# A change to a kernel

A Trainium2 kernel in raw Bass. Each change is traced through the code before it is run; then its result is given, and at the end why.

## The inputs

The reference program's inputs, by name, type and shape:

~~~text
L0_attn_x: float32 [2, 1024, 128]
L0_attn_Wqkv: float32 [128, 384]
L0_attn_Wo: float32 [128, 128]
L0_ffn_sg: float32 [352, 128]
L0_ffn_su: float32 [352, 128]
L0_ffn_sd: float32 [128, 352]
L0_ffn_rg: float32 [7, 352, 128]
L0_ffn_ru: float32 [7, 352, 128]
L0_ffn_rd: float32 [7, 128, 352]
L0_ffn_wr: float32 [7, 128]
L0_ffn_rb: float32 [7]
L1_attn_ln_gamma: float32 [128]
L1_attn_ln_beta: float32 [128]
L1_attn_W_qkv: float32 [384, 128]
L1_attn_b_qkv: float32 [384]
L1_attn_W_out: float32 [128, 128]
L1_attn_b_out: float32 [128]
L1_ffn_wq: float32 [128, 128]
L1_ffn_wk: float32 [128, 128]
L1_ffn_wv: float32 [128, 128]
L1_ffn_wp: float32 [128, 128]
L1_ffn_wo: float32 [128, 128]
L1_ffn_ln1_g: float32 [128]
L1_ffn_ln1_b: float32 [128]
L1_ffn_ln2_g: float32 [128]
L1_ffn_ln2_b: float32 [128]
L1_ffn_sel_w: float32 [128, 32]
L1_ffn_keys: float32 [32, 128, 128]
L1_ffn_values: float32 [32, 128, 128]
~~~

## The kernel

This version passes the check below. Parts that the changes do not touch are left out, as marked.

~~~python
from contextlib import ExitStack, contextmanager
import numpy as np
import concourse.bass as bass
from concourse import mybir
from concourse.alu_op_type import AluOpType as ALU
F32 = mybir.dt.float32
F32R = mybir.dt.float32r
BF16 = mybir.dt.bfloat16
ACT = mybir.ActivationFunctionType
AX = mybir.AxisListType
P = 128
NB, L = 2, 1024
H, DH = 16, 8
NH = NB * H
TT = NB * L // P
GT, GW = 4, 512
# ... lines 17 to 19 left out
SCALE = DH ** -0.5
KR = 32
MROW = 24
TERMS = 3
Q_PARTS, K_PARTS = (0, 0, 1), (0, 1, 0)
VC = 32
NE0, FI = 8, 352
FCH = [(0, 128), (128, 128), (256, 96)]
NE1 = 32
SLOTS = 4
def tables():
    t = np.arange(L, dtype=np.float32)
    inv = (1.0 / 10000.0 ** (np.arange(0, DH, 2, dtype=np.float32) / DH)).astype(np.float32)
    ang = (t[:, None] * inv[None, :]).astype(np.float32)
    ang = np.tile(np.concatenate([ang, ang], 1), (1, H)).T.astype(np.float64)
    sign = np.where(np.arange(P) % DH < DH // 2, -1.0, 1.0)[:, None]
# ... lines 36 to 41 left out
class Steps:
    def __init__(self, eng, sem):
        self.eng, self.sem, self.base, self.k, self.i, self.per = eng, sem, 0, 0, None, 0
    def now(self):
        return self.base + self.k if self.i is None else self.base + self.i * self.per + self.k
    def __call__(self, ins):
        ins.then_inc(self.sem, 1)
        self.k += 1
    def settle(self):
        self.eng.wait_ge(self.sem, self.now())
# ... lines 52 to 59 left out
def two_layers(nc, A, out):
    with ExitStack() as ctx:
        def sb(name, shape, dt=F32):
            return ctx.enter_context(nc.sbuf_tensor(name, shape, dt))
        def two(name, shape):
            with nc.sbuf_tensor(name + "_r", shape, F32R) as rounded:
                pass
            return sb(name, shape), rounded
        def sem(name):
            return ctx.enter_context(nc.semaphore(name))
        PS = ctx.enter_context(nc.psum_tensor("PS", [P, 8, GW], F32))
        def bank(b, dt=F32):
            return PS[:, b, :] if dt == F32 else PS[:, b, :].bitcast(dt)
# ... lines 73 to 78 left out
        X = sb("X", [P, TT, P])
        SRC = sb("SRC", [P, TT, P])
        XT = sb("XT", [P, TT * P])
        ident = sb("ident", [P, P])
        w_qkv = sb("w_qkv", [P, 3, 5 * P])
        w_out = sb("w_out", [P, 3, P])
        rope, rope_r = two("rope", [P, 2, L])
        rel = sb("rel", [P, 2, L])
        cols = sb("cols", [P, 8])
        rows = sb("rows", [P, 3, P])
        w_rt0 = sb("w_rt0", [P, 8])
        w_rt1 = sb("w_rt1", [P, NE1])
        Qs, Qs_r = two("Qs", [P, SLOTS, L])
        Ks, Ks_r = two("Ks", [P, SLOTS, L])
        Vt, Vt_r = two("Vt", [P, NH, QT, DH])
        Va = sb("Va", [P, SLOTS, QT, VC])
        M = sb("M", [P, SLOTS, QT])
        MT = sb("MT", [QT, SLOTS, P], F32R)
        PR, PR_r = two("PR", [P, 4, L])
        Ob = sb("Ob", [P, 2, 256])
        Ws, Ws_r = two("Ws", [KR, SLOTS, 2 * P])
        Ah = sb("Ah", [P, 2, L], F32R)
        Al = sb("Al", [P, 2, L], F32R)
        Eh = sb("Eh", [P, L], F32R)
        El = sb("El", [P, L], F32R)
        BIG, BIG_r = two("BIG", [P, 2 * QT * 4 * P])
        wp32 = BIG[:, 0:2 * P]
        Ahs = [Ah[:, 0, :], Ah[:, 1, :], BIG_r[:, 0:L], BIG_r[:, 2 * L:3 * L]]
        Als = [Al[:, 0, :], Al[:, 1, :], BIG_r[:, L:2 * L], BIG_r[:, 3 * L:4 * L]]
        wpp = BIG_r[:, 1024:1024 + 4 * P].rearrange("p (j f) -> p j f", j=2)
        st = sb("st", [P, GT, 6])
        mv = sb("mv", [P, GT, 2])
        sd = sb("sd", [P, 2, GT])
        xn = sb("xn", [P, GT, P])
        xTs = sb("xTs", [P, GW])
        qk = sb("qk", [P, 2, GW])
# ... lines 115 to 121 stand in the diff
        lg, lg2 = (BIG[:, k * 1024:k * 1024 + TT * (NE1 + 8)].rearrange("p (t x) -> p t x", t=TT) for k in range(2))
        gate = BIG[:, 2048:2048 + TT * NE1].rearrange("p (t x) -> p t x", t=TT)
        GTs = BIG[0:NE1, 4096:4096 + TT * P]
        m8 = sb("m8", [P, TT, 8])
        rp = sb("rp", [P, TT, 8])
        sm = sb("sm", [P, 2, TT])
        nil = sb("nil", [P, 1])
        gb = [Qs[:].rearrange("p s t -> p (s t)")[:, k * TT * P:(k + 1) * TT * P] for k in range(2)] + \
            [Ks[:].rearrange("p s t -> p (s t)")[:, TT * P:2 * TT * P]]
        wg = Ks[:].rearrange("p s t -> p (s t)")[:, 0:4 * FI].rearrange("p (s a f) -> p s a f", s=2, a=2)
        wd = Ks[:].rearrange("p s t -> p (s t)")[:, 4 * FI:4 * FI + 6 * P].rearrange("p (s c f) -> p s c f", s=2, c=3)
        h0 = BIG[:, 0:3 * GW].rearrange("p (c t) -> p c t", c=3)
        h0p = BIG_r[:, 3 * GW:15 * GW].rearrange("p (r a c t) -> p r a c t", r=2, a=2, c=3)
        sg = SRC[:].rearrange("p t d -> p (t d)")[:, 0:3 * GW].rearrange("p (c t) -> p c t", c=3)
        xw = rt
        xwp = [t[:].rearrange("p (a t) -> p a t", a=2) for t in (Eh, El)]
        wgp = [t.rearrange("p (r k f) -> p r k f", r=2, k=2) for t in (
            PR_r[:, 2:4, :].rearrange("p a t -> p (a t)")[:, 0:4 * FI],
            Vt_r[:].rearrange("p n k d -> p (n k d)")[:, 0:4 * FI])]
        wdp = rope_r[:].rearrange("p a t -> p (a t)")[:, 0:12 * P]\
            .rearrange("p (a r c f) -> p a r c f", a=2, r=2, c=3)
        we = Ks[:].rearrange("p s t -> p (s t)")[:, 0:4 * P].rearrange("p (s a f) -> p s a f", s=2, a=2)
        XTh, XTl = (t[:].rearrange("p a t -> p (a t)") for t in (Ah, Al))
        wsp = PR_r[:, 2:4, :].rearrange("p a (s k r f) -> p (a s) k r f", s=2, k=2, r=2)
        hf, hhi, hlo = (t[:, 4 * k * GW:4 * (k + 1) * GW].rearrange("p (a t) -> p a t", a=4)
                        for k, t in enumerate((BIG, BIG_r, BIG_r)))
        acc = PR[:].rearrange("p a (b t) -> p (a b) t", b=2)[:, 0:NG, :]
        x_in = [sem(f"x_in{g}") for g in range(NG)]
        w_in, rope_in, c_in = map(sem, "w_in rope_in c_in".split())
        stage = {e: sem(f"stage_{e}") for e in ("sp", "act", "pool", "pe", "dve")}
        own_dve, own_pool, own_act = sem("own_dve"), sem("own_pool"), sem("own_act")
        rs_in, rs_ok, rs_out, src_ok, xadd_ok = map(sem, "rs_in rs_ok rs_out src_ok xadd_ok".split())
# ... lines 154 to 161 stand in the diff
        w_out_ok = sem("w_out_ok")
        wp_in, table_in, table_split, wsplit = map(sem, "wp_in table_in table_split wsplit".split())
        qk_in = [sem(f"qk_in{s}") for s in range(SLOTS)]
        m_in = [sem(f"m_in{s}") for s in range(SLOTS)]
        o_out = [sem(f"o_out{s}") for s in range(2)]
        v_ready, s_done, max_done, mt_done, mt_copied = map(
            sem, "v_ready s_done max_done mt_done mt_copied".split())
        st_done, exp_done, pv_done, o_copied = map(
            sem, "st_done exp_done pv_done o_copied".split())
        pad_in, khi_ok, qhi_ok = map(sem, "pad_in khi_ok qhi_ok".split())
        ws_in = [sem(f"ws_in{s}") for s in range(SLOTS)]
        prep_ps, prep_mul, prep_add, prep_hi, prep_split = map(
            sem, "prep_ps prep_mul prep_add prep_hi prep_split".split())
        ew_in = [sem(f"ew_in{s}") for s in range(2)]
        gb_in = [sem(f"gb_in{s}") for s in range(3)]
        gt_ok_a, gt_out, hlo_ok_d = map(sem, "gt_ok_a gt_out hlo_ok_d".split())
        acc_zero = sem("acc_zero")
        g_ps, u_ps, xw_ok, sg_ok, h_ok, dn_ok, acc_ok = map(
            sem, "g_ps u_ps xw_ok sg_ok h_ok dn_ok acc_ok".split())
        whi_ok = sem("whi_ok")
        w0_ok, xhi_ok, xlo_ok, hi_ok, lo_ok = map(sem, "w0_ok xhi_ok xlo_ok hi_ok lo_ok".split())
        key_ps, hf_ok, hhi_ok, hlo_ok, wsp_ok, val_ok = map(
            sem, "key_ps hf_ok hhi_ok hlo_ok wsp_ok val_ok".split())
        y_out = sem("y_out")
        block = ctx.enter_context(nc.Block())
        N_CONST = 7
        def meet(eng, me, k):
            if k not in MEETINGS:
                return
            k = MEETINGS.index(k) + 1
# ... lines 192 to 207 left out
        def _(e):
# ... lines 209 to 213 left out
                    e.dma_start(ident[:], A["ident"]).then_inc(w_in, 16)
                    e.dma_start(w_qkv[:, 0, :], A["w_qkv"][:, 0, :]).then_inc(w_in, 16)
            e.dma_start(rope[:], A["rope"]).then_inc(rope_in, 16)
            for d, src, w in ((q_stack, 0, L), (k_stack, 1, L), (w_stack, 0, 2 * P)):
                e.dma_start(d[:, MROW:KR, :], A["pad"][src:src + 1, :, 0:w].broadcast_to([NH, KR - MROW, w]))\
                    .then_inc(pad_in, 16)
            loads = [(w_qkv[:, 1:3, :], A["w_qkv"][:, 1:3, :]), (w_out[:], A["w_out"]), (cols[:], A["cols"]),
                     (rows[:], A["rows"]), (rel[:], A["rel"][:, 1:3, :]), (w_rt0[:], A["w_rt0"]), (w_rt1[:], A["w_rt1"])]
            for dst, src in loads:
                e.dma_start(dst, src).then_inc(c_in, 16)
            assert len(loads) == N_CONST
            def q_out(a, g):
                b, half = g // 2, g % 2
                if a == 0:
                    e.wait_ge(split_q, g + 1)
                else:
# ... lines 230 to 236 stand in the diff
                    e.wait_ge(split_k, g + 1)
                else:
# ... lines 239 to 245 stand in the diff
            def sums_out(k, b):
                e.wait_ge(rs_ok, NB * k + b + 1)
                e.dma_start(r_dram[b].rearrange("h g (a q) -> (h g) a q", a=2), rs[:, b, :]).then_inc(rs_out, 16)
                e.wait_ge(rs_out, 16 * (NB * k + b + 1))
            def attention_in(k, b, half):
                u = 4 * k + 2 * b + half
                e.wait_ge(atn_ok, max(0, u - 1))
                heads = o_dram[H * b:H * b + H]
                for n in range(2):
                    g, q = 2 * half + n, slice(n * 256, (n + 1) * 256)
                    e.dma_start(atu[:, half, 0, q], heads[:, g, 0:DH, :]).then_inc(at_in[half], 16)
                    e.dma_start(atu[:, half, 1, q], r_dram[b, :, g, :].unsqueeze(1).broadcast_to([H, DH, 256]))\
                        .then_inc(at_in[half], 16)
            def load_qk(n, s):
                for to, of in ((Qs_r, q_stack), (Ks_r, k_stack)):
                    for r in range(4):
# ... lines 262 to 266 left out
            def attention(a):
# ... lines 268 to 297 left out
                for half in range(2):
                    attention_in(a, 0, half)
# ... lines 300 to 311 left out
            def gates_out(k):
                for g in range(NG):
# ... lines 314 to 317 left out
                    e.dma_start(g_dram[:, g * GW:(g + 1) * GW], GTs[:, g * GW:(g + 1) * GW]).then_inc(gt_out, 16)
# ... lines 319 to 336 left out
            QKV = [0, 2, 3]
            def front(f):
# ... lines 339 to 341 left out
                if f == 3:
                    e.dma_start(PR[:, 3, :], A["rel"][:, 0, :]).then_inc(table_in, 16)
                    e.wait_ge(wsplit, 1)
                    for b in range(NB):
                        for c in range(TERMS):
                            e.dma_start(w_stack[b * H:(b + 1) * H, c * DH:(c + 1) * DH, :],
                                        wpp[:, K_PARTS[c], :].bitcast(F32)).then_inc(w_out_ok, 16)
                if f in (1, 4):
                    for s in range(2):
                        load_expert(f // 4, s, s)
                if k is not None:
                    sums_out(k, 1)
                for g in range(NG):
                    if k is not None and g < 2:
                        attention_in(k, 1, g)
                    if f not in QKV:
# ... lines 358 to 365 stand in the diff
                            load_rel(0, 0)
                        else:
                            load_qk(0, 0)
                    q_out(a, g)
                    k_out(a, g)
                    if g == 2:
                        for n in range(1, 3):
                            if f == 3:
                                load_rel(n, n)
# ... lines 375 to 382 stand in the diff
            plan = [lambda: front(0), lambda: attention(0), lambda: front(1), lambda: experts(0), lambda: front(2),
                    attention1, lambda: front(3), lambda: attention(2), lambda: front(4), lambda: experts(1)]
            for k, run in enumerate(plan):
                run()
                meet(e, "sp", k + 1)
            o_t = out.rearrange("(t p) d -> p t d", p=P)
            for g in range(NG):
                e.wait_ge(xres, 4 + g + 1)
                e.dma_start(o_t[:, GT * g:GT * g + GT, :], X[:, GT * g:GT * g + GT, :]).then_inc(y_out, 16)
            e.wait_ge(y_out, 16 * NG)
        @block.tensor
        def _(e):
            start(e, "pe")
            e.wait_ge(w_in, 16 * 2)
            def products_read(n):
                e.wait_ge(qin_ok, n)
                e.wait_ge(kin_ok, n)
                e.wait_ge(v_ok, n)
            def transpose(dst, src):
                return e.transpose(dst, src, ident[:])
            def front(f):
                a = {1: 0, 3: 1, 4: 2}.get(f)
                a2 = {0: 0, 2: 1, 3: 2}.get(f)
# ... lines 406 to 421 left out
                for g in range(NG):
# ... lines 423 to 430 left out
                    if a2 is not None:
                        products_read(4 * a2 + g)
                        for w, bk in ((2, 3), (3, 4), (0, 1), (1, 2)):
                            if f == 0 or w % 2 == 0:
                                e.matmul(bank(bk), w_qkv[:, a2, w * P:(w + 1) * P], xTs[:], start=True, stop=True)\
                                    .then_inc(proj_ok, 1)
                        for t in range(GT):
                            m = e.matmul(PS[:, 5, t * P:(t + 1) * P], xTs[:, t * P:(t + 1) * P],
                                         w_qkv[:, a2, 4 * P:5 * P], start=True, stop=True)
                        m.then_inc(proj_ok, 1)
# ... lines 441 to 446 left out
                if a2 is None:
# ... lines 448 to 450 left out
            def attention(a):
                HB = NH * a
                def scores(n, s, qt):
                    e.wait_ge(max_done, 8 * (HB + n) + qt + 1)
                    for kh in range(2):
                        rows_ = slice((2 + kh) * KR, (3 + kh) * KR)
                        m = e.matmul(bank(2 + 2 * (qt % 2) + kh), Qs_r[rows_, s, qt * P:(qt + 1) * P],
                                     Ks_r[rows_, s, kh * GW:(kh + 1) * GW], start=True, stop=True)
# ... lines 459 to 463 left out
                def turned(n, s, x):
# ... lines 465 to 472 left out
                    e.matmul(bank(RING[(x if x < 4 else x + 1) % 3]), Ks_r[rows_, s, kt * P:(kt + 1) * P],
                             Qs_r[rows_, s, qh * GW:(qh + 1) * GW], start=True, stop=True).then_inc(st_done, 1)
# ... lines 475 to 525 left out
            def relative_attention():
                HB = 2 * NH
                def prep(n, s, p, block):
# ... lines 529 to 534 left out
                    e.matmul(bank(7), Ws_r[:, s, (p % 2) * P:(p % 2 + 1) * P],
                             Qs_r[0:KR, s, (p // 2) * GW:(p // 2 + 1) * GW], start=True, stop=True)\
                        .then_inc(prep_ps, 1)
                def stack_scores(n, s, qt, bk=2):
                    e.wait_ge(max_done, 2 + 8 * (HB + n) + qt - (2 if isinstance(n, int) and n < 2 else 0))
                    for kh in range(2):
                        rows_ = slice((2 + kh) * KR, (3 + kh) * KR)
                        e.matmul(bank(bk + kh), Qs_r[rows_, s, qt * P:(qt + 1) * P],
                                 Ks_r[rows_, s, kh * GW:(kh + 1) * GW], start=True, stop=False)
                def scores(n, s, qt, bk=2):
                    if qt % 4 == 0:
                        e.wait_ge(prep_split, 2 * n + qt // 4 + 1)
                    for kh in range(2):
                        m = e.matmul(bank(bk + kh), Ahs[s][:, qt * P:(qt + 1) * P], Eh[:, kh * GW:(kh + 1) * GW],
                                     start=False, stop=True)
                    m.then_inc(s_done, 1)
                def stack_turned(n, s, kt):
                    for qh in range(2):
                        e.wait_ge(exp_done, 2 + 16 * (HB + n) + 2 * (kt - 2) + qh + 1)
                        rows_ = slice(qh * KR, (qh + 1) * KR)
                        e.matmul(bank(TURN[kt % 2][qh]), Ks_r[rows_, s, kt * P:(kt + 1) * P],
                                 Qs_r[rows_, s, qh * GW:(qh + 1) * GW], start=True, stop=False)
                def turned(n, s, kt):
                    for qh in range(2):
                        for k, (a_part, e_part) in enumerate(((Ahs, El), (Als, Eh), (Ahs, Eh))):
                            m = e.matmul(bank(TURN[kt % 2][qh]), e_part[:, kt * P:(kt + 1) * P],
                                         a_part[s][:, qh * GW:(qh + 1) * GW], start=False, stop=(k == 2))
# ... lines 562 to 600 left out
                for n in range(2):
                    for half in range(2):
                        for p in range(2 * half, 2 * half + 2):
# ... lines 604 to 606 left out
                        for qt in range(4 * half, 4 * half + 4):
# ... lines 608 to 618 left out
            def zero_acc(k):
                e.wait_ge(acc_zero, k + 1)
                for b in range(4, 8):
                    e.matmul(bank(b), acc[:, 0, 0:P], acc[:, 0, :], start=True, stop=True, skip_group_check=True)
# ... lines 623 to 627 left out
            def experts0():
                zero_acc(0)
                x_parts = (XTh, XTl)
                def down(v, par, tg, c):
                    lo, w = FCH[c]
                    e.wait_ge(lo_ok, 3 * v + c + 1)
                    m = three(bank(4 + tg), [wdp[0:w, par, r, c, :] for r in range(2)],
# ... lines 635 to 637 left out
                def up(place, par, tg, c, k):
                    lo, w = FCH[c]
                    h = [xwp[r][:, tg % 2, :] for r in range(2)] if k else \
                        [x_parts[r][:, tg * GW:(tg + 1) * GW] for r in range(2)]
                    three(PS[0:w, (6 * tg + place) % 4, :], [wgp[par][:, r, k, lo:lo + w] for r in range(2)], h, True)\
# ... lines 643 to 678 left out
            def experts1():
                zero_acc(1)
                def values(s, tg):
                    three(bank(4 + tg), [wsp[:, s, 1, r, :] for r in range(2)], (hhi[:, tg, :], hlo[:, tg, :]), False)\
# ... lines 683 to 688 left out
                def unit(i, s, tg):
# ... lines 690 to 699 left out
                    cols_ = slice(tg * GW, (tg + 1) * GW)
                    three(bank(tg), [wsp[:, s, 0, r, :] for r in range(2)],
# ... lines 702 to 731 left out
        def _(e):
# ... lines 733 to 738 left out
            def layernorm(src, dst, before, done):
# ... lines 740 to 751 left out
                for t in range(GT):
                    ins = e.tensor_scalar(dst[:, t, :], src[:, t, :], mv[:, t, 0:1], sd[:, 1, t:t + 1],
                                          ALU.subtract, ALU.mult)
# ... lines 755 to 758 left out
            def front(f):
                a = {1: 0, 3: 1, 4: 2}.get(f)
                a2 = {0: 0, 2: 1, 3: 2}.get(f)
                def heads_in(g):
                    if a is None or g >= NG:
                        return
                    half = g % 2
                    e.wait_ge(at_in[half], 16 * 4 * (2 * a + g // 2 + 1))
                    e.tensor_tensor(atn[:, half, :], atu[:, half, 0, :], atu[:, half, 1, :], ALU.mult)\
# ... lines 768 to 795 left out
                for g in range(NG):
# ... lines 797 to 799 left out
                    if a2 is not None:
                        project(f, a2, g)
                if a2 is None:
                    route(f)
            def project(f, a2, g):
                b, half = g // 2, g % 2
                pr = 5 * g if f == 0 else 20 + 12 * (a2 - 1) + 3 * g
                tok = slice(half * GW, (half + 1) * GW)
                k_in = kin[g % 2]
                if f == 0:
                    e.wait_ge(split_k, 4 * a2 + max(0, g - 1))
                    e.wait_ge(rope_in, 16)
                    e.wait_ge(proj_ok, pr + 2)
                    own(e.tensor_tensor(rt[:, 0, :], bank(3), rope[:, 0, tok], ALU.mult))
                    own(e.tensor_tensor(rt[:, 1, :], bank(4), rope[:, 1, tok], ALU.mult))
                    own.settle()
                    e.tensor_tensor(k_in, rt[:, 0, :], rt[:, 1, :], ALU.add).then_inc(kin_ok, 1)
                    e.wait_ge(kin_ok, 4 * a2 + g + 1)
                    e.wait_ge(proj_ok, pr + 4)
                    e.wait_ge(split_q, g)
                    own(e.tensor_tensor(rt[:, 0, :], bank(1), rope[:, 0, tok], ALU.mult))
                    own(e.tensor_tensor(rt[:, 1, :], bank(2), rope[:, 1, tok], ALU.mult))
                    own.settle()
                    e.tensor_tensor(qk[:, 0, :], rt[:, 0, :], rt[:, 1, :], ALU.add).then_inc(qin_ok, 1)
                if f == 2:
                    e.wait_ge(proj_ok, pr + 3)
                    for t in range(GT):
                        m = e.tensor_tensor(Vt[:, H * b:H * b + H, half * GT + t, :],
                                            PS[:, 5, t * P:(t + 1) * P].rearrange("p (h d) -> p h d", h=H),
                                            rows[:, 0, :].rearrange("p (h d) -> p h d", h=H), ALU.add)
                        if t < GT - 1:
                            own(m)
# ... lines 832 to 844 stand in the diff
                        e.scalar_tensor_tensor(lo, bank(1), SCALE, hi, ALU.mult, ALU.subtract).then_inc(qin_ok, 1)
                own.settle()
                if g + 1 == NG:
                    e.wait_ge(v_ok, 4 * (a2 + 1))
            def route(f):
                m = f == 4
                ne, top = (NE1, 4) if m else (NE0 - 1, 2)
                own(e.memset(lg[:], -1.0))
                own(e.memset(rp[:], -1.0))
                own(e.memset(gate[:], 0.0))
                own.settle()
                own(e.memset(gate[:, :, 0:1], 1.0))
                own.settle()
                e.wait_ge(lgt_ok, NG * (1 + m))
                ps = PS[:, 7, :].rearrange("p (t x) -> p t x", t=TT)[:, :, 0:ne]
                val = lg[:, :, 0:ne]
                def each(v, k=ne):
                    return v.unsqueeze(2).broadcast_to([P, TT, k])
                if not m:
# ... lines 864 to 868 left out
                    e.tensor_tensor(val, lg2[:, :, 0:ne], each(sm[:, 0, :]), ALU.subtract).then_inc(ex_in, 1)
# ... lines 870 to 893 left out
                own(e.tensor_tensor(g0, val, lg2[:, :, 0:ne], ALU.subtract))
# ... lines 895 to 903 left out
                for g in range(0, NG, 2):
                    e.wait_ge(gtp_ok, NG * m + g + 1)
                    e.tensor_copy(GTs[:, g * GW:(g + 1) * GW], PS[0:NE1, g, :]).then_inc(gt_ok, 1)
# ... lines 907 to 921 left out
            def relative_attention():
                HB = 2 * NH
                def prep(n, s, p):
                    e.wait_ge(prep_ps, 4 * n + p + 1)
                    e.wait_ge(prep_add, 2 * n + p // 2)
                    e.tensor_tensor(tA[:, p % 2, :], bank(7), rel[:, p % 2, (p // 2) * GW:(p // 2 + 1) * GW],
# ... lines 928 to 940 left out
                for n in range(2):
                    for half in range(2):
                        for p in range(2 * half, 2 * half + 2):
                            prep(n + 1, n + 1, p)
                        for qt in range(4 * half, 4 * half + 4):
# ... lines 946 to 954 left out
            def experts0():
                zero_acc()
                def weights(x, par):
                    e.wait_ge(whi_ok, x + 1)
                    own(e.tensor_tensor(wgp[par][:, 1], wg[:, par], wgp[par][:, 0].bitcast(F32), ALU.subtract))
                    e.tensor_tensor(wdp[:, par, 1], wd[:, par], wdp[:, par, 0].bitcast(F32), ALU.subtract)\
                        .then_inc(w0_ok, 1)
                def gated(v, x, par, tg, k):
# ... lines 963 to 965 left out
                    e.tensor_tensor(xw[:, tg % 2, :], XT[:, tg * GW:(tg + 1) * GW], gb[par][:, tg * GW:(tg + 1) * GW],
                                    ALU.mult).then_inc(xw_ok, 1)
                def unit(x, par, tg, k, last):
# ... lines 969 to 974 left out
                    for c, (lo, w) in enumerate(FCH):
# ... lines 976 to 992 left out
            def experts1():
                e.memset(acc[:, 0, :], 0.0).then_inc(acc_zero, 1)
                def low(x, tg):
                    e.wait_ge(hhi_ok, NG * x + tg + 1)
                    e.tensor_tensor(hlo[:, tg, :], bank(tg), hhi[:, tg, :].bitcast(F32), ALU.subtract)\
                        .then_inc(hlo_ok_d, 1)
                def unit(x, tg):
                    slot, load = (x % 3, 4 + x // 3 + 1) if x % 3 < 2 else (2, x // 3 + 1)
                    gate_ = gb[slot][:, tg * GW:(tg + 1) * GW]
# ... lines 1002 to 1004 left out
                    if tg < 2:
                        if x > 0:
                            e.wait_ge(hlo_ok, 2 * (x - 1) + tg + 1)
                        e.scalar_tensor_tensor(hf[:, tg, :], bank(tg), 0.0, gate_, ALU.max, ALU.mult).then_inc(hf_ok, 1)
                    else:
                        e.scalar_tensor_tensor(bank(tg), bank(tg), 0.0, gate_, ALU.max, ALU.mult).then_inc(hf_ok, 1)
# ... lines 1011 to 1018 left out
            def back(k):
                e.wait_ge([dn_ok, val_ok][k], NG * [NE0, NE1][k])
                for g in range(NG):
                    e.tensor_copy(acc[:, g, :], bank(4 + g)).then_inc(acc_ok, 1)
            def back_in(k, g):
                e.wait_ge(wo_ok, [4, 16][k] + g + 1)
                xg = X[:, GT * g:GT * g + GT, :].rearrange("p t d -> p (t d)")
                e.tensor_tensor(xg, xg, bank(BACK[g]), ALU.add).then_inc(xres, 1)
                e.wait_ge(xres, 4 * k + g + 1)
# ... lines 1028 to 1030 left out
            def front3():
# ... lines 1032 to 1034 left out
                e.tensor_tensor(wpp[:, 1, :], wp32, wpp[:, 0, :].bitcast(F32), ALU.subtract).then_inc(wsplit, 1)
                front(3)
            plan = [lambda: front(0), lambda: attention(0), lambda: front(1), experts0, front2,
                    lambda: attention(1), front3, relative_attention, lambda: front(4), experts1]
            for k, run in enumerate(plan):
                run()
                meet(e, "dve", k + 1)
            back(1)
            for g in range(NG):
                back_in(1, g)
        @block.scalar
        def _(e):
            start(e, "act")
            norms = [0]
            def front(f):
                a2 = {0: 0, 2: 1, 3: 2}.get(f)
                def projected(g):
                    if a2 is None or g < 0:
                        return
                    b, half = g // 2, g % 2
# ... lines 1055 to 1078 stand in the diff
                                     .rearrange("p h t d -> p t h d"),
                                     PS[:, 5, :].rearrange("p (t h d) -> p t h d", t=GT, h=H), ACT.Copy)\
                            .then_inc(v_ok, 1)
                for g in range(NG):
                    for k in range(2 if f in (2, 3) else 1):
                        norms[0] += 1
                        e.wait_ge(var_ok, norms[0])
                        e.activation(sd[:, 0, :], sd[:, 0, :], ACT.Sqrt).then_inc(sd_ok, 1)
                    projected(g - 1)
                    e.wait_ge(xT_ok, 4 * f + g + 1)
                    if f >= 1:
                        e.wait_ge(xs_used, [0, 0, 4, 4, 4][f] + (g if f in (1, 4) else 0))
                    if f < 2:
                        e.activation(xTs[:], bank(0), ACT.Copy).then_inc(xs_ok, 1)
                    else:
                        c = {2: 0, 3: 4, 4: 6}[f]
                        e.activation(xTs[:], bank(0), ACT.Identity, scale=cols[:, c:c + 1],
                                     bias=cols[:, c + 1:c + 2]).then_inc(xs_ok, 1)
                projected(NG - 1)
                if f == 1:
                    e.wait_ge(ex_in, 1)
                    e.activation(lg[:, :, 0:NE0 - 1], lg[:, :, 0:NE0 - 1], ACT.Exp).then_inc(ex_ok, 1)
                if f == 4:
                    e.wait_ge(ex_in, 2)
                    e.activation(lg[:, :, 0:NE1], PS[:, 7, :].rearrange("p (t x) -> p t x", t=TT), ACT.Exp, scale=-1.0)\
                        .then_inc(ex_ok, 1)
                if f in (1, 4):
                    for g in range(1, NG, 2):
# ... lines 1107 to 1112 stand in the diff
                    e.wait_ge(pv_done, 4 + 8 * (HB + n + 1))
                    e.wait_ge(o_out[s % 2], 1 + 16 * (16 * a + pairs))
                    e.activation(Ob[:, s % 2, :], PS[:, 6, 0:256], ACT.Copy).then_inc(o_copied, 1)
                def max_copy(n, s):
                    e.wait_ge(mt_done, HB + n + 1)
                    e.activation(MT[:, s, :], PS[0:QT, RING[1], 0:P], ACT.Copy).then_inc(mt_copied, 1)
                def position(n, s, pairs, first=False, rows_next=True):
                    for x in range(16):
                        kt, qh = x // 2, x % 2
                        if x == 4:
                            if not first:
                                evacuate(n - 1, (s - 1) % SLOTS, pairs)
                            if rows_next:
                                max_copy(n + 1, (s + 1) % SLOTS)
                        e.wait_ge(st_done, 1 + 16 * (HB + n) + x + 1)
                        if qh == 0:
                            e.wait_ge(pv_done, 8 * (HB + n) + kt + 1)
# ... lines 1130 to 1135 stand in the diff
                    for s in range(1, SLOTS + 1):
                        position(SLOTS * i + s, s % SLOTS, 2 * i + (s - 1) // 2)
                for s in range(1, SLOTS):
                    position(NH - SLOTS + s, s, NH // 2 - 2 + (s - 1) // 2, rows_next=s < 3)
                evacuate(NH - 1, 3, NH // 2 - 1)
            def relative_attention():
                HB = 2 * NH
                def evacuate(n, s, pairs):
                    e.wait_ge(pv_done, 4 + 8 * (HB + n + 1))
                    e.wait_ge(o_out[s % 2], 1 + 16 * (16 * 2 + pairs))
                    e.activation(Ob[:, s % 2, :], PS[:, 6, 0:256], ACT.Copy).then_inc(o_copied, 1)
                def max_copy(n, s):
                    e.wait_ge(mt_done, HB + n + 1)
                    e.activation(MT[:, s, :], PS[0:QT, 7, 0:P], ACT.Copy).then_inc(mt_copied, 1)
                def high(n, s, h):
                    e.wait_ge(prep_add, 2 * n + h + 1)
                    e.activation(Ahs[s][:, h * GW:(h + 1) * GW], At[:, h, :], ACT.Copy).then_inc(prep_hi, 1)
                def position(n, s, pairs, first=False, prepare=True, rows_next=True):
                    for kt in range(QT):
                        for qh in range(2):
                            e.wait_ge(st_done, 1 + 16 * (HB + n) + 2 * kt + qh + 1)
                            if qh == 0:
                                e.wait_ge(pv_done, 8 * (HB + n) + kt + 1)
                            e.activation(PR[:, kt % 4, qh * GW:(qh + 1) * GW], bank(TURN[kt % 2][qh]), ACT.Exp)\
                                .then_inc(exp_done, 1)
                        if kt == 0 and not first:
                            evacuate(n - 1, (s - 1) % SLOTS, pairs)
                        if kt == 1 and rows_next:
                            max_copy(n + 1, (s + 1) % SLOTS)
                        if prepare and kt in (4, 6):
                            high(n + 3, (s + 3) % SLOTS, kt // 2 - 2)
# ... lines 1167 to 1172 stand in the diff
                position(0, 0, 0, first=True)
                with e.Fori(0, NH // SLOTS - 1) as i:
                    for s in range(1, SLOTS + 1):
                        position(SLOTS * i + s, s % SLOTS, 2 * i + (s - 1) // 2)
                for s in range(1, SLOTS):
                    position(NH - SLOTS + s, s, NH // 2 - 2 + (s - 1) // 2, prepare=False, rows_next=s < 3)
                evacuate(NH - 1, 3, NH // 2 - 1)
            def experts0():
                def high(v, tg, c):
                    w = FCH[c][1]
                    e.wait_ge(h_ok, 3 * v + c + 1)
                    e.wait_ge(dn_ok, count(v - 1))
                    e.activation(h0p[0:w, 0, tg % 2, c, :], h0[0:w, c, :], ACT.Copy).then_inc(hi_ok, 1)
                def high_x(v, tg):
                    e.wait_ge(xw_ok, v + 1)
                    e.wait_ge(u_ps, count(3 * v - 3))
                    e.activation(xwp[0][:, tg % 2, :], xw[:, tg % 2, :], ACT.Copy).then_inc(xhi_ok, 1)
                def weights(x, par, k):
                    e.wait_ge(ew_in[par], 32 * (k + 1))
                    e.wait_ge(dn_ok, count(NG * (x - 1)))
                    e.activation(wgp[par][:, 0], wg[:, par], ACT.Copy)
                    e.activation(wdp[:, par, 0], wd[:, par], ACT.Copy).then_inc(whi_ok, 1)
# ... lines 1195 to 1223 left out
            def experts1():
                def high(v, tg):
# ... lines 1226 to 1228 left out
                    e.activation(hhi[:, tg, :], hf[:, tg, :] if tg < 2 else bank(tg), ACT.Copy).then_inc(hhi_ok, 1)
                def weights(x, s, k):
# ... lines 1231 to 1233 left out
                    e.activation(wsp[:, s, :, 0, :], we[:, s % 2], ACT.Copy).then_inc(whi_ok, 1)
# ... lines 1235 to 1257 left out
        def _(e):
# ... lines 1259 to 1262 left out
            own(e.memset(Va[:, :, :, DH:DH + 1], 1.0))
# ... lines 1264 to 1269 left out
            def front(f):
                def residual(g):
                    if f not in (2, 3) or g >= NG:
                        return
                    xg = X[:, GT * g:GT * g + GT, :]
                    e.wait_ge(src_ok, 4 * (f - 2) + g + 1)
                    ins = e.tensor_tensor(xg, xg, SRC[:, GT * g:GT * g + GT, :], ALU.add)
                    if f == 2:
                        own(ins)
                        own.settle()
                        ins = e.tensor_tensor(xg, xg, rows[:, 1, :].unsqueeze(1).broadcast_to([P, GT, P]), ALU.add)
                    ins.then_inc(xadd_ok, 1)
                if f == 3:
                    e.wait_ge(table_in, 16)
                    own(copy(Eh[:], PR[:, 3, :]))
                    own.settle()
                    e.tensor_tensor(El[:], PR[:, 3, :], Eh[:].bitcast(F32), ALU.subtract).then_inc(table_split, 1)
                residual(0)
                for g in range(NG):
# ... lines 1289 to 1298 stand in the diff
                        cols_ = slice(g * GW, (g + 1) * GW)
                        if f == 1:
                            own(copy(XT[:, cols_], xTs[:]))
                        own(copy(XTh[:, cols_], xTs[:]))
                        own.settle()
                        e.tensor_tensor(XTl[:, cols_], xTs[:], XTh[:, cols_].bitcast(F32), ALU.subtract)\
                            .then_inc(xs_used, 1)
                if f in (1, 4):
                    e.wait_ge(xs_used, [4, 8][f == 4])
            def value_slot(n, s, ready):
                copy(Va[:, s, :, 0:DH], Vt[:, bass.ds(n, 1), :, :].rearrange("p n k d -> p (n k) d"))\
                    .then_inc(ready, 1)
            def attention(a):
                HB = NH * a
                e.wait_ge(v_ok, 4 * a + 4)
                for n in range(SLOTS):
                    value_slot(n, n, v_ready)
# ... lines 1316 to 1320 left out
            def relative_attention():
                HB = 2 * NH
                def add(n, s, h):
# ... lines 1324 to 1326 left out
                    e.tensor_tensor(Als[s][:, h * GW:(h + 1) * GW], At[:, h, :],
                                    Ahs[s][:, h * GW:(h + 1) * GW].bitcast(F32), ALU.subtract).then_inc(prep_split, 1)
                e.wait_ge(v_ok, 12)
# ... lines 1330 to 1343 left out
            def experts0():
                def low(v, tg, c):
                    w = FCH[c][1]
                    e.wait_ge(hi_ok, 3 * v + c + 1)
                    e.tensor_tensor(h0p[0:w, 1, tg % 2, c, :], h0[0:w, c, :], h0p[0:w, 0, tg % 2, c, :].bitcast(F32),
                                    ALU.subtract).then_inc(lo_ok, 1)
                def low_x(v, tg):
                    e.wait_ge(xhi_ok, v + 1)
                    e.tensor_tensor(xwp[1][:, tg % 2, :], xw[:, tg % 2, :], xwp[0][:, tg % 2, :].bitcast(F32),
                                    ALU.subtract).then_inc(xlo_ok, 1)
# ... lines 1354 to 1371 left out
            def experts1():
                def weights(x, s):
                    e.wait_ge(whi_ok, NE0 + x + 1)
                    e.tensor_tensor(wsp[:, s, :, 1, :], we[:, s % 2], wsp[:, s, :, 0, :].bitcast(F32), ALU.subtract)\
                        .then_inc(wsp_ok, 1)
                def expert(x, s, last=False):
                    for tg in range(2):
                        e.wait_ge(hhi_ok, NG * x + tg + 1)
                        e.tensor_tensor(hlo[:, tg, :], hf[:, tg, :], hhi[:, tg, :].bitcast(F32), ALU.subtract)\
# ... lines 1381 to 1395 left out
SHAPES = {
    "x": ([TT * P, P], F32), "ident": ([P, P], F32), "w_qkv": ([P, 3, 5 * P], F32),
    "rope": ([P, 2, L], F32), "w_out": ([P, 3, P], F32), "cols": ([P, 8], F32), "rows": ([P, 3, P], F32),
# ... lines 1399 to 1402 left out
def layout(i):
    i = {k: np.asarray(v) for k, v in i.items()}
    half = DH // 2
    swap = np.arange(P).reshape(H, 2, half)[:, ::-1].reshape(-1)
# ... lines 1407 to 1416 left out
    cols = np.stack([i["L1_attn_ln_gamma"], i["L1_attn_ln_beta"], b1[0:P], b1[P:2 * P],
# ... lines 1418 to 1428 left out
    for c, (lo, w) in enumerate(FCH):
        dn[:, 0:w, c, :] = down[:, :, lo:lo + w].transpose(0, 2, 1)
# ... lines 1431 to 1436 left out
    return {
        "x": i["L0_attn_x"].reshape(TT * P, P), "ident": np.eye(P, dtype=np.float32),
        "w_qkv": w_qkv, "rope": rope, "w_out": w_out, "cols": cols, "rows": rows, "rel": rel, "w_rt0": w_rt0,
# ... lines 1440 to 1456 left out
~~~

## The check

Each version is built for the chip and then run in the instruction-level simulator with its race detector on. The run must end, and the outputs must be finite and agree with the reference within bounds. A version can fail by a data race, a semaphore race, a deadlock, NaN or inf, wrong values, a read of memory that it has not written, or a refusal by the build. The simulator fills memory that was never written with NaN and refuses most reads of bytes that still belong to an earlier tile.

## Change 1, to the kernel above

~~~diff
--- before.py
+++ after.py
@@ -115,7 +115,7 @@
         rt = sb("rt", [P, 2, GW])
         At, tA = qk, rt
         kin = [qk[:, 1, :], PR[:, 2, 0:GW]]
-        hl = sb("hl", [P, 2, 2, GW], F32R)
+        hls = [sb("hl", [P, 2, 2, GW], F32R), PR_r[:, 0:2, :].rearrange("p a (b t) -> p a b t", b=2)]
         rs = sb("rs", [P, NB, P])
         atu = rope[:].rearrange("p a (b t) -> p a b t", b=2)
         atn = sb("atn", [P, 2, GW])
@@ -154,8 +154,9 @@
         at_in = [sem(f"at_in{s}") for s in range(2)]
         atn_ok, wo_ok, var_ok, sd_ok, xn_ok, xT_ok, xs_ok, xs_used = map(
             sem, "atn_ok wo_ok var_ok sd_ok xn_ok xT_ok xs_ok xs_used".split())
-        proj_ok, split_k, stq_out, stk_out, v_ok, xres = map(
-            sem, "proj_ok split_k stq_out stk_out v_ok xres".split())
+        proj_ok, split_k, v_ok, xres = map(sem, "proj_ok split_k v_ok xres".split())
+        stq_out = [sem(f"stq_out{s}") for s in range(2)]
+        stk_out = [sem(f"stk_out{s}") for s in range(2)]
         qin_ok = sem("qin_ok")
         kin_ok, split_q, lgt_ok, ex_in, ex_ok, gate_ok, gtp_ok, gt_ok = map(
             sem, "kin_ok split_q lgt_ok ex_in ex_ok gate_ok gtp_ok gt_ok".split())
@@ -230,7 +231,8 @@
                     e.wait_ge(qin_ok, 4 * a + g + 1)
                 d = q_stack[b * H:(b + 1) * H, :, half * GW:(half + 1) * GW]
                 for c in range(TERMS):
-                    e.dma_start(d[:, c * DH:(c + 1) * DH, :], hl[:, 0, Q_PARTS[c], :].bitcast(F32)).then_inc(stq_out, 16)
+                    e.dma_start(d[:, c * DH:(c + 1) * DH, :], hls[g % 2][:, 0, Q_PARTS[c], :].bitcast(F32))\
+                        .then_inc(stq_out[half], 16)
             def k_out(a, g):
                 b, half = g // 2, g % 2
                 if a == 0:
@@ -239,7 +241,8 @@
                     e.wait_ge(kin_ok, 4 * a + g + 1)
                 d = k_stack[b * H:(b + 1) * H, :, half * GW:(half + 1) * GW]
                 for c in range(TERMS):
-                    e.dma_start(d[:, c * DH:(c + 1) * DH, :], hl[:, 1, K_PARTS[c], :].bitcast(F32)).then_inc(stk_out, 16)
+                    e.dma_start(d[:, c * DH:(c + 1) * DH, :], hls[g % 2][:, 1, K_PARTS[c], :].bitcast(F32))\
+                        .then_inc(stk_out[half], 16)
             def sums_in(k, b):
                 e.dma_start(rs[:, b, :], o_dram[H * b:H * b + H, :, DH, :]
                             .rearrange("h g (a q) -> (h g) a q", a=2)).then_inc(rs_in, 16)
@@ -358,8 +361,9 @@
                         continue
                     a = QKV.index(f)
                     if g == 2:
-                        e.wait_ge(stq_out, 16 * TERMS * (4 * a + 2))
-                        e.wait_ge(stk_out, 16 * TERMS * (4 * a + 2))
+                        for half in range(2):
+                            e.wait_ge(stq_out[half], 16 * TERMS * (2 * a + 1))
+                            e.wait_ge(stk_out[half], 16 * TERMS * (2 * a + 1))
                         e.wait_ge(pad_in, 16 * 3)
                         if f == 3:
                             e.wait_ge(w_out_ok, 16 * 6)
@@ -375,8 +379,9 @@
                             else:
                                 load_qk(n, n)
                 if f in QKV:
-                    e.wait_ge(stq_out, 16 * 12 * (QKV.index(f) + 1))
-                    e.wait_ge(stk_out, 16 * 12 * (QKV.index(f) + 1))
+                    for half in range(2):
+                        e.wait_ge(stq_out[half], 16 * TERMS * 2 * (QKV.index(f) + 1))
+                        e.wait_ge(stk_out[half], 16 * TERMS * 2 * (QKV.index(f) + 1))
             def attention1():
                 e.dma_start(wp32, A["wpT"]).then_inc(wp_in, 16)
                 attention(1)
@@ -832,13 +837,13 @@
                     m.then_inc(v_ok, 1)
                 if f > 0:
                     e.wait_ge(khi_ok, 4 * a2 + g + 1)
-                    hi, lo = hl[:, 1, 0, :].bitcast(F32), hl[:, 1, 1, :]
+                    hi, lo = hls[g % 2][:, 1, 0, :].bitcast(F32), hls[g % 2][:, 1, 1, :]
                     if f == 2:
                         e.scalar_tensor_tensor(lo, bank(3), cols[:, 3:4], hi, ALU.add, ALU.subtract).then_inc(kin_ok, 1)
                     else:
                         e.tensor_tensor(lo, bank(3), hi, ALU.subtract).then_inc(kin_ok, 1)
                     e.wait_ge(qhi_ok, 4 * a2 + g + 1)
-                    hi, lo = hl[:, 0, 0, :].bitcast(F32), hl[:, 0, 1, :]
+                    hi, lo = hls[g % 2][:, 0, 0, :].bitcast(F32), hls[g % 2][:, 0, 1, :]
                     if f == 2:
                         e.scalar_tensor_tensor(lo, bank(1), cols[:, 2:3], hi, ALU.add, ALU.subtract).then_inc(qin_ok, 1)
                     else:
@@ -1055,24 +1060,24 @@
                     pr = 5 * g if f == 0 else 20 + 12 * (a2 - 1) + 3 * g
                     if f == 0:
                         e.wait_ge(kin_ok, g + 1)
-                        e.wait_ge(stk_out, 16 * TERMS * g)
-                        e.activation(hl[:, 1, 0, :], kin[half], ACT.Copy).then_inc(khi_ok, 1)
+                        e.wait_ge(stk_out[half], 16 * TERMS * (g // 2))
+                        e.activation(hls[g % 2][:, 1, 0, :], kin[half], ACT.Copy).then_inc(khi_ok, 1)
                         e.wait_ge(qin_ok, g + 1)
-                        e.wait_ge(stq_out, 16 * TERMS * g)
-                        e.activation(hl[:, 0, 0, :], qk[:, 0, :], ACT.Copy).then_inc(qhi_ok, 1)
+                        e.wait_ge(stq_out[half], 16 * TERMS * (g // 2))
+                        e.activation(hls[g % 2][:, 0, 0, :], qk[:, 0, :], ACT.Copy).then_inc(qhi_ok, 1)
                     else:
                         e.wait_ge(proj_ok, pr + 1)
-                        e.wait_ge(stk_out, 16 * TERMS * (4 * a2 + g))
+                        e.wait_ge(stk_out[half], 16 * TERMS * (2 * a2 + g // 2))
                         if f == 2:
-                            e.activation(hl[:, 1, 0, :], bank(3), ACT.Identity, bias=cols[:, 3:4]).then_inc(khi_ok, 1)
+                            e.activation(hls[g % 2][:, 1, 0, :], bank(3), ACT.Identity, bias=cols[:, 3:4]).then_inc(khi_ok, 1)
                         else:
-                            e.activation(hl[:, 1, 0, :], bank(3), ACT.Copy).then_inc(khi_ok, 1)
+                            e.activation(hls[g % 2][:, 1, 0, :], bank(3), ACT.Copy).then_inc(khi_ok, 1)
                         e.wait_ge(proj_ok, pr + 2)
-                        e.wait_ge(stq_out, 16 * TERMS * (4 * a2 + g))
+                        e.wait_ge(stq_out[half], 16 * TERMS * (2 * a2 + g // 2))
                         if f == 2:
-                            e.activation(hl[:, 0, 0, :], bank(1), ACT.Identity, bias=cols[:, 2:3]).then_inc(qhi_ok, 1)
+                            e.activation(hls[g % 2][:, 0, 0, :], bank(1), ACT.Identity, bias=cols[:, 2:3]).then_inc(qhi_ok, 1)
                         else:
-                            e.activation(hl[:, 0, 0, :], bank(1), ACT.Copy, scale=SCALE).then_inc(qhi_ok, 1)
+                            e.activation(hls[g % 2][:, 0, 0, :], bank(1), ACT.Copy, scale=SCALE).then_inc(qhi_ok, 1)
                     if f != 2:
                         e.wait_ge(proj_ok, pr + (5 if f == 0 else 3))
                         e.activation(Vt[:, H * b:H * b + H, half * GT:half * GT + GT, :]
@@ -1107,6 +1112,10 @@
                         e.wait_ge(gtp_ok, NG * (f // 4) + g + 1)
                         e.activation(GTs[:, g * GW:(g + 1) * GW], PS[0:NE1, g, :], ACT.Copy).then_inc(gt_ok_a, 1)
                     e.wait_ge(gt_ok_a, 2 * (f // 4) + 2)
+            def stacks_stored(a):
+                for half in range(2):
+                    e.wait_ge(stq_out[half], 16 * TERMS * 2 * (a + 1))
+                    e.wait_ge(stk_out[half], 16 * TERMS * 2 * (a + 1))
             def attention(a):
                 HB = NH * a
                 def evacuate(n, s, pairs):
@@ -1130,6 +1139,7 @@
                         e.activation(PR[:, kt % 4, qh * GW:(qh + 1) * GW], bank(RING[(x if x < 4 else x + 1) % 3]),
                                      ACT.Exp, scale=SCALE).then_inc(exp_done, 1)
                 e.wait_ge(c_in, 16 * N_CONST)
+                stacks_stored(a)
                 max_copy(0, 0)
                 position(0, 0, 0, first=True)
                 with e.Fori(0, NH // SLOTS - 1) as i:
@@ -1167,6 +1177,7 @@
                 for n in range(2):
                     for h in range(2):
                         high(n, n, h)
+                stacks_stored(2)
                 high(2, 2, 0)
                 max_copy(0, 0)
                 high(2, 2, 1)
@@ -1289,10 +1300,10 @@
                     residual(g + 1)
                     if f == 0:
                         e.wait_ge(khi_ok, g + 1)
-                        e.tensor_tensor(hl[:, 1, 1, :], kin[g % 2], hl[:, 1, 0, :].bitcast(F32), ALU.subtract)\
+                        e.tensor_tensor(hls[g % 2][:, 1, 1, :], kin[g % 2], hls[g % 2][:, 1, 0, :].bitcast(F32), ALU.subtract)\
                             .then_inc(split_k, 1)
                         e.wait_ge(qhi_ok, g + 1)
-                        e.tensor_tensor(hl[:, 0, 1, :], qk[:, 0, :], hl[:, 0, 0, :].bitcast(F32), ALU.subtract)\
+                        e.tensor_tensor(hls[g % 2][:, 0, 1, :], qk[:, 0, :], hls[g % 2][:, 0, 0, :].bitcast(F32), ALU.subtract)\
                             .then_inc(split_q, 1)
                     elif f in (1, 4):
                         e.wait_ge(xs_ok, 4 * f + g + 1)
~~~

### Trace

1. The hunks in order.
- `hl` becomes `hls`, two buffers: the old `hl`, and a view of `PR_r[:, 0:2, :]`.
- `stq_out` and `stk_out` become two semaphores each.
- `q_out` and `k_out` read `hls[g % 2]` and increment `[half]`.
- SP's wait at `g == 2` and its wait at the end of a front are split over the halves.
- DVE's `project` writes the low parts into `hls[g % 2]`.
- ACT's `projected` writes the high parts there and waits on `[half]`.
- `stacks_stored(a)` is added and called in both ACT attention functions before PR is written.
- Pool's `f == 0` split uses `hls[g % 2]`.

2. Shapes and operands. `PR_r` is [P, 4, 1024] in F32R. Two rows split with `b=2` give [P, 2, 2, 512], the shape of `hl`. `hls[1][:, 0, 0]` is PR row 0, columns 0 to 511; `[:, 0, 1]` is the rest of row 0; `[:, 1, 0]` and `[:, 1, 1]` are the halves of row 1. PR and `PR_r` are made before this line. The operands remain SBUF operands of ACT, DVE, Pool and DMA, in the old dtypes, starting at partition 0. Nothing new is allocated in SBUF, and two semaphores are added; the printed names come to roughly 110, against the 256 the Trainium skill gives. No refusal follows here.

3. Semaphore counts. `half` is `g % 2`, and each g issues three stores of 16 per stack.
- First trip, a2 = 0: g = 0 and g = 1 wait for 0.
- g = 2 waits for `stk_out[0] >= 48`. Before it only g = 0 has incremented that semaphore, by 3 × 16 = 48.
- g = 3 waits for `stk_out[1] >= 48`, the three stores of g = 1.
- Middle, a2 = 1: g = 0 waits for 96, which is all of half 0 of the previous front; g = 2 waits for 144.
- Last, a2 = 2: g = 3 waits for 48 × 5 = 240, against a final 288.

Can a later store supply part of a count? The Trainium skill warns that two DMAs in flight on one semaphore can fill an intermediate count. Here the store of g + 2 waits for `split_k` or `kin_ok`, which follow `khi_ok`, which follows ACT's wait for the store of g. So each wait asks for every increment issued so far on that semaphore. The split is what makes this true, since g and g + 1 may now be in flight together.

4. SP. At `g == 2` it waits for `16 * TERMS * (2 * a + 1)` on both halves: 48, 144, 240. Only g = 0 and g = 1 of that front have been issued, so batch 0 of the stacks is whole before `load_qk(0, 0)` or `load_rel(0, 0)`. At the end the waits are 96, 192, 288, which equal six stores per half per front. These counts close.

5. The low and high parts at g and g + 2. For f = 0, ACT writes `hls[g % 2][:, 1, 0, :]` after the store of g - 2. Pool writes `[:, 1, 1, :]` after `khi_ok >= g + 1`, so it inherits that order. SP's store waits for `split_k >= g + 1`. The Q side has the same chain through `qhi_ok` and `split_q`. For f > 0, DVE waits for `khi_ok` and `qhi_ok` in Pool's place.

Did the old wait for the store of g - 1 also guard `kin` or `qk`? DVE guards those itself: `split_k` at `max(0, g - 1)` covers the two `kin` buffers, and `split_q, g` covers `qk[:, 0, :]`. PSUM banks 1, 3 and 5 are held by `products_read`, which waits for `kin_ok`, `qin_ok` and `v_ok`, not for the stores. The weaker wait exposes neither.

6. PR before the new writes. In front 0, `kin[1]` is `PR[:, 2, 0:GW]`, row 2, disjoint from rows 0 and 1. In front 3, the table DMA fills row 3, also disjoint. Could front 3 overwrite probabilities still being read by attention 1? ACT waits for `proj_ok`, incremented by projection matmuls that follow attention 1 in TensorE's program. The Trainium skill states that matmuls complete in program order, so earlier PV reads are finished.

7. PR after the new writes. ACT's first exp in attention writes PR row 0. `stacks_stored(a)` now waits for 96 × (a + 1) on all four semaphores, so no store is still reading rows 0 and 1. In `relative_attention` it comes before `position(0, 0, 0, first=True)`; the earlier `high(n, n, h)` calls write `Ahs`, not PR. Front 2 is followed by attention 1 with a = 1, giving 192, and front 3 by a = 2, giving 288.

Can the wait block for ever? ACT has run `projected(NG - 1)` by then, and the last stores need only Pool or DVE work that follows it. The stores do not depend on ACT's attention work in any printed line.

8. The other alias is `acc = PR[:]...[:, 0:NG, :]`, the same rows 0 and 1. Row by row, `hls[1][:, 0, 0]` is acc 0, `[:, 0, 1]` is acc 1, `[:, 1, 0]` is acc 2 and `[:, 1, 1]` is acc 3. Front 1 and front 4 do not project, so `experts0` and `experts1` themselves meet no new writer. The results of `experts0` matter in front 2: `back(0)` copies banks 4 to 7 into acc, TensorE turns them into `bank(BACK[g])`, and `back_in(0, g)` adds them to X.

9. Does ACT's projection of g = 1 in front 2 overwrite acc 2 before TensorE has read it? ACT writes after `proj_ok >= 20 + 3 + 1 = 24`, a matmul of g = 1. If TensorE turns all four acc tiles before its g loop, program order puts every acc read before that matmul. If it turned acc 3 inside trip g = 2, DVE's write of `hls[1][:, 1, 1, :]` at g = 1 would race with it. TensorE's lines that read acc in front 2 are left out.

The printed lines bear on it in part: `back` on DVE copies all four tiles in one loop, and `BACK[g]` indexes a bank per g. Front 2 uses banks 0, 1, 3 and 5, which leaves four others, room for all four turns at once. Pool's `residual(g + 1)` also shows later groups prepared ahead. Nothing printed puts an acc read late, and nothing printed proves that all four come first.

10. DVE's own copies into acc are ordered: TensorE's turns wait on data derived from them, and `layernorm` of g = 0 needs `back_in`, so the copies precede projection 1 through `proj_ok`. `zero_acc` reads acc 0 before the expert loops, long before front 2.

11. Weighing. Counts, buffer reuse, exps after the stores, and the deadlock question all close on printed lines. The riskiest new access is ACT's write of `hls[1]` over acc in front 2. It is closed by `proj_ok` together with TensorE's in-order completion, provided the unprinted turns come before the projections of g = 1. The forecast is a pass, with a data race there as the remaining danger.

Verdict before the run: it passes the check (chance of passing: 73 in 100).

### Result

The version passed the check. It also gave the right result on a Trainium2 chip.

## Why change 1 passed

A near version failed with a semaphore race:

~~~text
SemaphoreRace: Activation (I-9057) waits for semaphore $133 stk_out >= 48, which can be met by SP (I-76) (incremented it to 16), SP (I-77) (incremented it to 32), SP (I-78) (incremented it to 48) and also by SP (I-84) (incremented it to 64), SP (I-85) (incremented it to 80), SP (I-86) (incremented it to 96): on hardware the wait may pass after either.
~~~

From that version to this one (the hunks that bear on the fault; 4 others are left out):

~~~diff
--- before.py
+++ after.py
@@ -155,6 +155,7 @@
         atn_ok, wo_ok, var_ok, sd_ok, xn_ok, xT_ok, xs_ok, xs_used = map(
             sem, "atn_ok wo_ok var_ok sd_ok xn_ok xT_ok xs_ok xs_used".split())
-        proj_ok, split_k, stq_out, stk_out, v_ok, xres = map(
-            sem, "proj_ok split_k stq_out stk_out v_ok xres".split())
+        proj_ok, split_k, v_ok, xres = map(sem, "proj_ok split_k v_ok xres".split())
+        stq_out = [sem(f"stq_out{s}") for s in range(2)]
+        stk_out = [sem(f"stk_out{s}") for s in range(2)]
         qin_ok = sem("qin_ok")
         kin_ok, split_q, lgt_ok, ex_in, ex_ok, gate_ok, gtp_ok, gt_ok = map(
@@ -231,5 +232,6 @@
                 d = q_stack[b * H:(b + 1) * H, :, half * GW:(half + 1) * GW]
                 for c in range(TERMS):
-                    e.dma_start(d[:, c * DH:(c + 1) * DH, :], hls[g % 2][:, 0, Q_PARTS[c], :].bitcast(F32)).then_inc(stq_out, 16)
+                    e.dma_start(d[:, c * DH:(c + 1) * DH, :], hls[g % 2][:, 0, Q_PARTS[c], :].bitcast(F32))\
+                        .then_inc(stq_out[half], 16)
             def k_out(a, g):
                 b, half = g // 2, g % 2
@@ -240,5 +242,6 @@
                 d = k_stack[b * H:(b + 1) * H, :, half * GW:(half + 1) * GW]
                 for c in range(TERMS):
-                    e.dma_start(d[:, c * DH:(c + 1) * DH, :], hls[g % 2][:, 1, K_PARTS[c], :].bitcast(F32)).then_inc(stk_out, 16)
+                    e.dma_start(d[:, c * DH:(c + 1) * DH, :], hls[g % 2][:, 1, K_PARTS[c], :].bitcast(F32))\
+                        .then_inc(stk_out[half], 16)
             def sums_in(k, b):
                 e.dma_start(rs[:, b, :], o_dram[H * b:H * b + H, :, DH, :]
@@ -1056,12 +1061,12 @@
                     if f == 0:
                         e.wait_ge(kin_ok, g + 1)
-                        e.wait_ge(stk_out, 16 * TERMS * max(0, g - 1))
+                        e.wait_ge(stk_out[half], 16 * TERMS * (g // 2))
                         e.activation(hls[g % 2][:, 1, 0, :], kin[half], ACT.Copy).then_inc(khi_ok, 1)
                         e.wait_ge(qin_ok, g + 1)
-                        e.wait_ge(stq_out, 16 * TERMS * max(0, g - 1))
+                        e.wait_ge(stq_out[half], 16 * TERMS * (g // 2))
                         e.activation(hls[g % 2][:, 0, 0, :], qk[:, 0, :], ACT.Copy).then_inc(qhi_ok, 1)
                     else:
                         e.wait_ge(proj_ok, pr + 1)
-                        e.wait_ge(stk_out, 16 * TERMS * (4 * a2 + max(0, g - 1)))
+                        e.wait_ge(stk_out[half], 16 * TERMS * (2 * a2 + g // 2))
                         if f == 2:
                             e.activation(hls[g % 2][:, 1, 0, :], bank(3), ACT.Identity, bias=cols[:, 3:4]).then_inc(khi_ok, 1)
@@ -1069,5 +1074,5 @@
                             e.activation(hls[g % 2][:, 1, 0, :], bank(3), ACT.Copy).then_inc(khi_ok, 1)
                         e.wait_ge(proj_ok, pr + 2)
-                        e.wait_ge(stq_out, 16 * TERMS * (4 * a2 + max(0, g - 1)))
+                        e.wait_ge(stq_out[half], 16 * TERMS * (2 * a2 + g // 2))
                         if f == 2:
                             e.activation(hls[g % 2][:, 0, 0, :], bank(1), ACT.Identity, bias=cols[:, 2:3]).then_inc(qhi_ok, 1)
@@ -1108,4 +1113,8 @@
                         e.activation(GTs[:, g * GW:(g + 1) * GW], PS[0:NE1, g, :], ACT.Copy).then_inc(gt_ok_a, 1)
                     e.wait_ge(gt_ok_a, 2 * (f // 4) + 2)
+            def stacks_stored(a):
+                for half in range(2):
+                    e.wait_ge(stq_out[half], 16 * TERMS * 2 * (a + 1))
+                    e.wait_ge(stk_out[half], 16 * TERMS * 2 * (a + 1))
             def attention(a):
                 HB = NH * a
~~~

The easiest place to break is ACT reusing `hls[g % 2]` while two groups' stores are in flight.

In the near version `stk_out` is one semaphore, and at g = 2 of front 0 ACT waits for `16 * TERMS * max(0, g - 1)`, which is 48. The three stores of g = 0 reach 48, but the stores of g = 1 need no wait on those of g = 0 and add to the same count. The message lists both triples: I-76 to I-78 and I-84 to I-86. `stq_out` had the same form (not run as a message). The kernel before the change waited for `16 * TERMS * g`, every earlier store, so its one semaphore was unambiguous.

In this version `stk_out[half]` takes stores of one parity. At g = 2 the wait for `16 * TERMS * (g // 2)`, again 48, can be met only by the three stores of g = 0. The next on that semaphore, g = 2's own, needs `split_k` (front 0) or `kin_ok`, which follow `khi_ok`, incremented after this wait.

The rule is in the message, and the Trainium skill's DMA page agrees: DMAs in flight on one semaphore can fill each other's count; keep one per in-flight slot. `stacks_stored(a)` then holds exp off PR rows 0 and 1.

The trace in hindsight. The forecast was right. Step 3 decided it: it asked whether a later store could supply part of a count and closed that through `khi_ok`, the same hazard the near version's message reports. Recounted: 48 at g = 2, 96, 144 and 240 in later fronts, 288 final, and `proj_ok` 24 in step 9 all hold.



Step 9 rested on left-out lines: where TensorE reads acc in front 2 is not printed, and "room for all four turns at once" is a guess from bank numbers. Steps 8 and 10 lean on the same lines. The pass settles this for the race detector, and the chip gave the right result, but neither shows which order those lines use.

To carry over. When a DMA source buffer is doubled and a wait is relaxed to leave the newest stores in flight, check that each wait counts every increment on its semaphore that is ordered neither after the wait nor after the increments the wait counts; one semaphore per slot achieves this here.
